# A change to a kernel

A Trainium2 kernel in raw Bass. Each change is traced through the code before it is run; then its result is given, and at the end why.

## The inputs

From the reference program:

~~~python
kernel_name = 'mk_perceiver_d1_seqx_r8_3fe034'
~~~

The reference program's inputs, by name, type and shape:

~~~text
x: float32 [128, 32, 128]
ctx_1024: float32 [128, 257, 128]
mask_BxS_bf1: bool [128, 32]
L0_xattn_attn_norm_w: float32 [2, 128]
L0_xattn_Wq: float32 [2, 128, 1024]
L0_xattn_Wk: float32 [2, 128, 1024]
L0_xattn_Wv: float32 [2, 128, 1024]
L0_xattn_Wo: float32 [2, 1024, 128]
L0_xattn_bo: float32 [2, 128]
L0_xattn_cross_norm_w: float32 [2, 128]
L0_xattn_cWq: float32 [2, 128, 1024]
L0_xattn_cWk: float32 [2, 128, 1024]
L0_xattn_cWv: float32 [2, 128, 1024]
L0_xattn_cWo: float32 [2, 1024, 128]
L0_xattn_cbo: float32 [2, 128]
L0_xattn_ff_norm_w: float32 [2, 128]
L0_xattn_ff_w1: float32 [2, 128, 512]
L0_xattn_ff_b1: float32 [2, 512]
L0_xattn_ff_w2: float32 [2, 512, 128]
L0_xattn_ff_b2: float32 [2, 128]
L0_xattn_norm_out_w: float32 [128]
L0_xattn_proj_w: float32 [128, 128]
L0_xattn_proj_b: float32 [128]
L0_attn_Wq: float32 [128, 128]
L0_attn_Wk: float32 [128, 128]
L0_attn_Wv: float32 [128, 128]
L0_attn_Wo: float32 [128, 128]
L0_ffn_wq: float32 [128, 128]
L0_ffn_bq: float32 [128]
L0_ffn_wk: float32 [128, 128]
L0_ffn_bk: float32 [128]
L0_ffn_wv: float32 [128, 128]
L0_ffn_bv: float32 [128]
L0_ffn_wo: float32 [128, 128]
L0_ffn_bo: float32 [128]
L0_ffn_ln1_g: float32 [128]
L0_ffn_ln1_b: float32 [128]
L0_ffn_ln2_g: float32 [128]
L0_ffn_ln2_b: float32 [128]
L0_ffn_wr: float32 [128, 8]
L0_ffn_w1: float32 [8, 128, 512]
L0_ffn_b1: float32 [8, 512]
L0_ffn_w2: float32 [8, 512, 128]
L0_ffn_b2: float32 [8, 128]
~~~

## The kernel

This version passes the check below. Parts that the changes do not touch are left out, as marked.

~~~python
from contextlib import ExitStack, contextmanager
import numpy as np
import concourse.bass as bass
from concourse import mybir
F32 = mybir.dt.float32
U8 = mybir.dt.uint8
ALU = mybir.AluOpType
ACT = mybir.ActivationFunctionType
AX = mybir.AxisListType
P = 128
B, S, D = 128, 32, 128
BT = P // S
NT = B // BT
LAYERS = 2
NH, DH, ROT = 16, 64, 32
NG = 4
HG = NH // NG
SK = 257
# ... lines 19 to 30 left out
def in_pairs(eng, count, tile):
    with eng.Fori(0, count // 2 - 1) as u:
        tile(2 * u, 0, False)
# ... lines 34 to 39 stand in the diff
    def go(self, ins):
        self.n += 1
        ins.then_inc(self.sem, 1)
    def __call__(self, ins):
        self.go(ins)
        self.eng.wait_ge(self.sem, self.base + self.n)
class Core:
    def __init__(self, nc, dram, stack):
        self.nc, self.dram, self.stack = nc, dram, stack
        self.PS = stack.enter_context(nc.psum_tensor("PS", [P, 8, 512], F32))
        self.X = self.buffer(stack, "X", [P, NT, D])
        self.ident = self.buffer(stack, "ident", [P, P])
# ... lines 52 to 54 left out
        self.rstd = self.buffer(stack, "rstd", [P, NT, 1])
        self.x_tiles = dram["x"].rearrange("(t b) s d -> (b s) t d", b=BT)
    def sem(self, name):
        self.sems.append(self.nc.alloc_semaphore(name=name))
# ... lines 59 to 74 left out
        self.core = core
# ... lines 76 to 107 left out
def build(nc, dram):
    with ExitStack() as top:
        core = Core(nc, dram, top)
# ... lines 111 to 122 left out
        HB = core.buffer(top, "HB", [P, NT, D])
# ... lines 124 to 136 left out
def normalise(core, dst, src, name):
    nc, done = core.nc, core.sem(name)
# ... lines 139 to 145 left out
def heads(width, g):
    per = P // width
    first = g % per + 4 * per * (g // per)
    return range(first, first + 4 * per, per)
def perceiver(core, st):
    nc, dram = core.nc, core.dram
    def buf(name, shape, dt=F32):
        return core.buffer(st, name, shape, dt)
# ... lines 154 to 156 left out
    W = {n: buf("w_" + n, [P, NH * ROT]) for n in ("sqR", "skR", "sqN", "skN", "cqR", "ckR")}
# ... lines 158 to 233 left out
class Rope:
    def __init__(self, nc, step, raw, keep, cos, sin, out, swap):
        self.nc, self.step, self.raw, self.keep, self.cos, self.sin, self.out, self.swap = (
            nc, step, raw, keep, cos, sin, out, swap)
    def first(self):
        self.step.go(self.nc.vector.tensor_tensor(self.keep, self.raw, self.cos, ALU.mult))
        self.step(self.nc.vector.stream_shuffle(self.raw, self.raw, self.swap))
    def second(self):
        self.step(self.nc.vector.tensor_tensor(self.raw, self.raw, self.sin, ALU.mult))
        return self.nc.vector.tensor_tensor(self.out, self.raw, self.keep, ALU.add)
# ... lines 244 to 268 stand in the diff
            SCj = SC.rearrange("p (m j) -> p m j", j=S)
            flat = lambda a: a[:].rearrange("p g n -> p (g n)")
            def per_row(v):
                return v[:].unsqueeze(2).to_broadcast([P, NG * BT, S])
            with nc.Block() as block:
                @block.gpsimd
                def _(pool):
                    nc.gpsimd.memset(QD[:], 0.0).then_inc(s["zeroed"], 1)
                    with pool.Fori(0, NT) as n:
                        pool.wait_ge(s["k_turned"], 2 * n + 2)
                        nc.gpsimd.tensor_copy(allow[:, 0, :], mask_bytes[:, n, :]).then_inc(s["pool_steps"], 1)
                        pool.wait_ge(s["pool_steps"], n + 1)
                        pool.sem_inc(s["held"], 1)
                        nc.gpsimd.tensor_scalar(forbid[:], allow[:], -1.0, BIG, ALU.add,
# ... lines 283 to 291 stand in the diff
                            dve.wait_ge(s["rot_ready"], 2 * n + k + 1)
                            if k == 1:
                                dve.wait_ge(s["q_turned"], n + 1)
                            bc = lambda a: tables[a][:, 0:S].unsqueeze(1).to_broadcast([P, NG * BT, S])
                            rope = Rope(nc, step, view(PS[:, k, :]), view(keep[:]), bc(c), bc(i), view(flat(QR)),
                                        SWAP_HALVES)
                            rope.first()
                            if k == 0:
                                rope.second().then_inc(s["q_turned"], 1)
                                continue
                            step(nc.vector.tensor_tensor(rope.raw, rope.raw, rope.sin, ALU.mult))
                            for pair in range(2):
                                r = slice(64 * pair, 64 * pair + 64)
                                nc.vector.tensor_tensor(K[r, :, pair, :],
# ... lines 306 to 347 stand in the diff
                            nc.scalar.activation(K[r, :, pair, :], PS[r, 3, :].rearrange("p (g n) -> p g n", g=NG),
                                                 ACT.Copy).then_inc(s["k_plain_kept"], 1)
                    def rotated(n):
                        act.wait_ge(s["q_turned"], n + 1)
                        for h in range(HG):
# ... lines 353 to 398 stand in the diff
                                        PS[64 * pair:64 * pair + 64, 4, g * P + b * S:g * P + (b + 1) * S],
# ... lines 400 to 429 stand in the diff
        names = ("h_ready", "hT_ready", "hT_kept", "rot_ready", "q_turned", "q_rot_spread", "q_plain_ready",
                 "q_plain_kept", "ctxT_ready", "ctxT_kept", "last_kept", "k_ready", "k_turned", "scores_ready",
                 "top_ready", "exp_done", "inverse_ready", "pT_ready", "pT_kept", "u_ready", "last_part_ready",
                 "u_normed", "uT_ready", "uT_kept", "out_ready", "x_added", "dve_steps", "zeroed", "held")
        self.sems = {n: core.sem("cross_" + n) for n in names}
        self.sems["ctx_loaded"] = [core.sem(f"cross_ctx_loaded{b}") for b in range(BT)]
    def run(self, W, VO, QK, norm_row, bias_row, tables, last_rows_T):
        core, nc, PS, X, s = self.core, self.core.nc, self.core.PS, self.core.X, self.sems
        NS = BT * NG
        NK = 2 * BT
        KEEP_Q, KEEP_K, ADD = 3, 3, 1
        TILE_STEPS = NK * KEEP_K + KEEP_Q + ADD
        ctx = core.dram["ctx"]
        with ExitStack() as st:
            def buf(name, shape):
                return core.buffer(st, "cross_" + name, shape)
            H, HT = buf("H", [P, D]), buf("HT", [P, P])
# ... lines 447 to 454 left out
            PR = [buf(f"PR{i}", [P, SK]) for i in range(4)]
            PT = [buf(f"PT{i}", [P, 2, P]) for i in range(2)]
            last_part = [buf(f"last_part{i}", [P, D]) for i in range(2)]
            U = [buf(f"U{i}", [P, D]) for i in range(2)]
            UT = buf("UT", [P, NH, BT, S])
            minus_top, total, inverse = buf("minus_top", [P, NS]), buf("total", [P, NS]), buf("inverse", [P, NS])
            def pair(src):
                return tables[src][:].unsqueeze(1).to_broadcast([P, 2, SK])
# ... lines 463 to 474 stand in the diff
                    def load(t, b):
                        row = BT * t + b
                        sp.dma_start(C[b][:], ctx[row, 0:2 * P, :].rearrange("(c p) d -> p c d", p=P))\
# ... lines 478 to 482 left out
                    with sp.Fori(0, NT - 1) as t:
                        for b in range(BT):
                            sp.wait_ge(s["u_normed"], t * NS + NG * (b + 1))
                            load(t + 1, b)
                @block.gpsimd
                def _(pool):
# ... lines 489 to 495 left out
                    def tile(n, parity, first, last):
                        for q in range(NS):
# ... lines 498 to 502 left out
                            pool.wait_ge(s["inverse_ready"], NS * n + q + 1)
                            wait(pool, "u_normed", NS * n + q - 1)
                            pool.sem_inc(s["held"], 1)
                            nc.gpsimd.tensor_scalar(last_part[q % 2][:], last_bc[b][:], PR[q % 4][:, SK - 1:SK],
                                                    inverse[:, q:q + 1], ALU.mult, ALU.mult)\
# ... lines 508 to 514 stand in the diff
                        nc.vector.scalar_tensor_tensor(H[:], X[:, n, :], core.rstd[:, n, :], norm_row[:],
                                                       ALU.mult, ALU.mult).then_inc(s["h_ready"], 1)
                    def key_rope(step, b, half):
                        return Rope(nc, step, PS[:, 0:2, 0:SK], keep[:], pair("cos_k"), pair("sin_k"),
                                    KR[b % 2][:, 2 * half:2 * half + 2, :], SWAP_HALVES)
                    def keys_first(step, n, b, half):
                        dve.wait_ge(s["k_ready"], NK * n + 2 * b + half + 1)
                        wait(dve, "k_turned", NK * n + 2 * b + half)
                        key_rope(step, b, half).first()
                    def keys_second(step, n, b, half):
                        key_rope(step, b, half).second().then_inc(s["k_turned"], 1)
# ... lines 526 to 530 left out
                    def add_out(step, n):
                        dve.wait_ge(s["out_ready"], n + 1)
                        nc.vector.tensor_tensor(X[:, n, :], X[:, n, :], PS[:, 6, 0:D], ALU.add)\
                          .then_inc(s["x_added"], 1)
                        dve.wait_ge(s["x_added"], n + 1)
                        step.go(nc.vector.tensor_tensor(X[:, n, :], X[:, n, :], bias_row[:], ALU.add))
                    def tile(n, parity, first, last):
                        step = Steps(dve, s["dve_steps"], 2 * KEEP_K + KEEP_Q + n * TILE_STEPS - (0 if first else ADD))
                        for q in range(NS + 2 * last):
                            b, g = divmod(q, NG)
                            if q < NS:
                                dve.wait_ge(s["scores_ready"], NS * n + q + 1)
                                nc.vector.tensor_reduce(minus_top[:, q:q + 1], PS[:, 2 + q % 2, 0:SK], AX.X, ALU.max,
                                                        negate=True).then_inc(s["top_ready"], 1)
                                if not (last and b + 1 == BT):
                                    (keys_first, keys_second)[g % 2](step, n, b + 1, g // 2)
                            if (q >= 1 or not first) and q <= NS:
                                r = (q - 1) % NS
                                dve.wait_ge(s["exp_done"], NS * n + q)
                                nc.vector.reciprocal(inverse[:, r:r + 1], total[:, r:r + 1])\
                                  .then_inc(s["inverse_ready"], 1)
                            if q >= 2 or not first:
                                r = (q - 2) % NS
                                dve.wait_ge(s["u_ready"], NS * n + q - 1)
                                dve.wait_ge(s["last_part_ready"], NS * n + q - 1)
                                dve.wait_ge(s["inverse_ready"], NS * n + q - 1)
                                wait(dve, "uT_ready", NS * n + q - 3)
                                nc.vector.scalar_tensor_tensor(U[q % 2][:], PS[:, 5, 0:D], inverse[:, r:r + 1],
                                                               last_part[q % 2][:], ALU.mult,
                                                               ALU.add).then_inc(s["u_normed"], 1)
                            if q == 4 and not last:
                                hidden(n + 1)
                            if q == 4 and not first:
                                add_out(step, n - 1)
                            if q == 8 and not last:
                                dve.wait_ge(s["rot_ready"], n + 2)
                                query_rope(step, 6).first()
                            if q == 9 and not last:
                                query_rope(step, 6).second().then_inc(s["q_turned"], 1)
                        assert step.n == TILE_STEPS - ADD * first - (2 * KEEP_K + KEEP_Q) * last
                    step = Steps(dve, s["dve_steps"], 0)
                    hidden(0)
                    keys_first(step, 0, 0, 0)
                    keys_second(step, 0, 0, 0)
                    dve.wait_ge(s["rot_ready"], 1)
                    query_rope(step, 5).first()
# ... lines 577 to 583 stand in the diff
                    def keep_ctxT(n, b):
                        act.wait_ge(s["ctxT_ready"], BT * n + b + 1)
                        nc.scalar.activation(ctxT[:, b % BT, 0:2 * P], PS[:, 6, 0:2 * P],
                                             ACT.Copy).then_inc(s["ctxT_kept"], 1)
                    def keep_hT(n, bank):
                        act.wait_ge(s["hT_ready"], n + 1)
                        nc.scalar.activation(HT[:], PS[:, bank, 0:P], ACT.Copy).then_inc(s["hT_kept"], 1)
# ... lines 591 to 595 left out
                    def spread(n, parity, h):
                        act.wait_ge(s["q_turned"], n + 1)
# ... lines 598 to 600 left out
                    def tile(n, parity, first, last):
                        for q in range(NS + 3 * last):
                            b, g = divmod(q, NG)
                            if q < NS:
                                act.wait_ge(s["top_ready"], NS * n + q + 1)
                                wait(act, "pT_ready", NS * n + q - 3)
                                wait(act, "last_part_ready", NS * n + q - 3)
                                nc.scalar.activation(PR[q % 4][:], PS[:, 2 + q % 2, 0:SK], ACT.Exp,
                                                     bias=minus_top[:, q:q + 1],
                                                     accum_out=total[:, q:q + 1]).then_inc(s["exp_done"], 1)
                            if (1 <= q or not first) and q <= NS:
                                act.wait_ge(s["pT_ready"], NS * n + q)
                                wait(act, "u_ready", NS * n + q - 2)
                                nc.scalar.activation(PT[(q - 1) % 2][:].rearrange("p c n -> p (c n)"),
                                                     PS[:, 4, 0:2 * P], ACT.Copy).then_inc(s["pT_kept"], 1)
                            if q >= 3 or not first:
                                act.wait_ge(s["uT_ready"], NS * n + q - 2)
# ... lines 618 to 632 left out
                    keep_hT(0, 7)
                    for g in range(NG):
                        keep_plain(0, 0, g, (2, 3, 4, 7)[g])
# ... lines 636 to 642 stand in the diff
                        pe.wait_ge(s["ctx_loaded"][b % BT], 32 * (n + b // BT) + 32)
                        for c in range(2):
                            ins = nc.tensor.transpose(PS[:, 6, c * P:(c + 1) * P], C[b % BT][:, c, :], core.ident[:])
                        ins.then_inc(s["ctxT_ready"], 1)
                    def keys(n, b, half):
                        pe.wait_ge(s["ctxT_kept"], BT * n + b + 1)
                        pe.wait_ge(s["last_kept"], BT * n + b + 1)
                        wait(pe, "k_turned", NK * n + 2 * b + half)
                        for i in range(2):
                            g = 2 * half + i
                            ins = nc.tensor.matmul(PS[:, i, 0:SK], W["ckR"][:, g * P:(g + 1) * P],
                                                   ctxT[:, b % BT, :], start=True, stop=True)
                        ins.then_inc(s["k_ready"], 1)
                    def turn_h(n, bank):
                        pe.wait_ge(s["h_ready"], n + 1)
                        nc.tensor.transpose(PS[:, bank, 0:P], H[:], core.ident[:]).then_inc(s["hT_ready"], 1)
                    def rotary_queries(bank):
# ... lines 660 to 662 left out
                        ins.then_inc(s["rot_ready"], 1)
                    def plain_queries(g, bank):
                        for h in range(HG):
                            ins = nc.tensor.matmul(PS[:, bank, h * P:(h + 1) * P], QK[:, g * HG + h, :], HT[:],
                                                   start=True, stop=True)
                        ins.then_inc(s["q_plain_ready"], 1)
                    def out_tile(n):
                        pe.wait_ge(s["uT_kept"], NS * n + NS)
                        for h in range(NH):
                            ins = nc.tensor.matmul(PS[:, 6, 0:D], UT[:, h].rearrange("p b i -> p (b i)"),
                                                   VO[:, h, :], start=(h == 0), stop=(h == NH - 1))
                        ins.then_inc(s["out_ready"], 1)
                    def bank6(n, q, last):
                        if q == 2:
                            pe.wait_ge(s["q_plain_kept"], NG * n + NG)
                            turn_ctx(n, 2)
                        if q == 3 and not (isinstance(n, int) and n == 0):
                            pe.wait_ge(s["ctxT_kept"], BT * n + 3)
                            out_tile(n - 1)
                        if q == 5 and not last:
                            pe.wait_ge(s["ctxT_kept"], BT * n + 3)
                            wait(pe, "x_added", n)
                            turn_h(n + 1, 6)
                        if q == 6:
                            if last:
                                pe.wait_ge(s["x_added"], n)
                            else:
                                pe.wait_ge(s["hT_kept"], n + 2)
# ... lines 691 to 693 left out
                        if q == 7:
                            pe.wait_ge(s["ctxT_kept"], BT * n + 4)
                            rotary_queries(6)
                        if q == 10:
                            pe.wait_ge(s["q_turned"], n + 2)
# ... lines 699 to 702 left out
                        if q in PLAIN_AT:
                            g = PLAIN_AT.index(q)
                            if g in (0, 3):
                                pe.wait_ge(s["ctxT_kept"], BT * n + (5 if g == 0 else 6))
# ... lines 707 to 709 left out
                    def tile(n, parity, first, last):
                        for q in range(NS + 3 * last):
                            b, g = divmod(q, NG)
                            if q < NS:
# ... lines 714 to 719 left out
                                if g % 2 == 0:
                                    pe.wait_ge(s["k_turned"], NK * n + 2 * b + g // 2 + 1)
                                wait(pe, "exp_done", NS * n + q - 1)
                                out = PS[:, 2 + q % 2, 0:SK]
                                nc.tensor.matmul(out, QN[parity][:, g, b].rearrange("p h i -> p (h i)"),
                                                 ctxT[:, b, :], start=True, stop=False)
                                nc.tensor.matmul(out, QRd[parity][:, g, b].rearrange("p h i -> p (h i)"),
                                                 KR[b % 2][:, g, :], start=False, stop=True)\
                                  .then_inc(s["scores_ready"], 1)
                                if g % 2 == 0 and not (last and b + 1 == BT):
                                    keys(n, b + 1, g // 2)
                                bank6(n, q, last)
                            if (1 <= q or not first) and q <= NS:
                                pe.wait_ge(s["exp_done"], NS * n + q)
                                wait(pe, "pT_kept", NS * n + q - 1)
                                for c in range(2):
                                    ins = nc.tensor.transpose(PS[:, 4, c * P:(c + 1) * P],
                                                              PR[(q - 1) % 4][:, c * P:(c + 1) * P], core.ident[:])
                                ins.then_inc(s["pT_ready"], 1)
                            if (2 <= q or not first) and q <= NS + 1:
                                pe.wait_ge(s["pT_kept"], NS * n + q - 1)
                                wait(pe, "u_normed", NS * n + q - 2)
                                for c in range(2):
                                    ins = nc.tensor.matmul(PS[:, 5, 0:D], PT[q % 2][:, c, :],
                                                           C[(q - 2) % NS // NG][:, c, :], start=(c == 0),
                                                           stop=(c == 1))
                                ins.then_inc(s["u_ready"], 1)
                            if q >= 3 or not first:
                                pe.wait_ge(s["u_normed"], NS * n + q - 2)
                                wait(pe, "uT_kept", NS * n + q - 3)
                                nc.tensor.transpose(PS[:, 7, 0:P], U[(q - 3) % 2][:], core.ident[:])\
                                  .then_inc(s["uT_ready"], 1)
                    pe.wait_ge(s["zeroed"], 2)
                    turn_ctx(0, 0)
                    turn_h(0, 7)
                    keys(0, 0, 0)
                    pe.wait_ge(s["hT_kept"], 1)
                    rotary_queries(5)
                    for g in range(NG):
# ... lines 759 to 765 stand in the diff
    def __init__(self, core):
        self.core = core
        names = ("h_ready", "hT_ready", "hT_kept", "hidden_ready", "gelu_done", "out_ready", "added", "done")
        self.sems = {n: core.sem("ffn_" + n) for n in names}
    def run(self, W1, W2, b1, norm_row, bias_row):
        core, nc, PS, s = self.core, self.core.nc, self.core.PS, self.sems
# ... lines 772 to 774 left out
        with ExitStack() as st:
            H = core.buffer(st, "ffn_H", [P, 4, D])
            HT = core.buffer(st, "ffn_HT", [P, 4 * P])
            G = [core.buffer(st, f"ffn_G{i}", [P, FC, 4 * P]) for i in range(2)]
            with nc.Block() as block:
                @block.vector
                def _(dve):
                    def front(n):
                        for j in range(4):
                            nc.vector.scalar_tensor_tensor(H[:, j, :], X4[:, n, j, :], R4[:, n, j, :], norm_row[:],
                                                           ALU.mult, ALU.mult).then_inc(s["h_ready"], 1)
                        dve.wait_ge(s["hT_ready"], n + 1)
                        nc.vector.tensor_copy(HT[:], PS[:, 0, :]).then_inc(s["hT_kept"], 1)
                    def tile(n, parity, last):
                        if not last:
                            front(n + 1)
                        dve.wait_ge(s["out_ready"], n + 1)
                        nc.vector.tensor_tensor(X4[:, n], X4[:, n], PS[:, 5, :].rearrange("p (j d) -> p j d", j=4),
                                                ALU.add).then_inc(s["added"], 1)
                        dve.wait_ge(s["added"], n + 1)
                        nc.vector.tensor_tensor(X4[:, n], X4[:, n], bias_row[:].unsqueeze(1).to_broadcast([P, 4, D]),
                                                ALU.add).then_inc(s["done"], 1)
# ... lines 797 to 801 left out
                    def tile(n, parity, last):
                        for c in range(FC):
                            act.wait_ge(s["hidden_ready"], FC * n + c + 1)
                            nc.scalar.activation(G[parity][:, c, :], PS[:, 1 + c, :], ACT.Gelu,
                                                 bias=b1[:, c:c + 1]).then_inc(s["gelu_done"], 1)
                    in_pairs(act, NU, tile)
                @block.tensor
                def _(pe):
                    def front(n, first):
                        pe.wait_ge(s["h_ready"], 4 * n + 4)
                        for j in range(4):
                            ins = nc.tensor.transpose(PS[:, 0, j * P:(j + 1) * P], H[:, j, :], core.ident[:])
                        ins.then_inc(s["hT_ready"], 1)
                        pe.wait_ge(s["hT_kept"], n + 1)
                        for c in range(FC):
                            if not first:
                                pe.wait_ge(s["gelu_done"], FC * (n - 1) + c + 1)
                            nc.tensor.matmul(PS[:, 1 + c, :], W1[:, c * P:(c + 1) * P], HT[:],
                                             start=True, stop=True).then_inc(s["hidden_ready"], 1)
                    def tile(n, parity, last):
                        if not last:
                            front(n + 1, False)
                        else:
                            pe.wait_ge(s["added"], n)
                        pe.wait_ge(s["gelu_done"], FC * n + FC)
                        for j in range(4):
                            for c in range(FC):
                                ins = nc.tensor.matmul(PS[:, 5, j * D:(j + 1) * D],
                                                       G[parity][:, c, j * P:(j + 1) * P],
                                                       W2[:, c, :], start=(c == 0), stop=(c == FC - 1))
                        ins.then_inc(s["out_ready"], 1)
                    front(0, True)
                    in_pairs(pe, NU, tile)
def project(core, st, HB):
    nc, PS, dram = core.nc, core.PS, core.dram
# ... lines 837 to 841 left out
    loaded, h_ready, hT_ready, hT_kept, out_ready, added, done = (
        core.sem("proj_" + n) for n in ("loaded", "h_ready", "hT_ready", "hT_kept", "out_ready", "added", "done"))
    H = core.buffer(st, "proj_H", [P, 4, D])
    HT = core.buffer(st, "proj_HT", [P, 4 * P])
    Wp = core.buffer(st, "proj_W", [P, D])
    norm_row, bias_row = core.buffer(st, "proj_norm", [P, D]), core.buffer(st, "proj_bias", [P, D])
# ... lines 848 to 887 left out
class SmallAttention:
    def __init__(self, core, st):
        self.core = core
        buf = lambda name, shape: core.buffer(st, "small_" + name, shape)
# ... lines 892 to 896 left out
        self.H, self.HT = buf("H", [P, D]), buf("HT", [P, P])
# ... lines 898 to 900 left out
        self.PR, self.PT = buf("PR", [P, NG, P]), buf("PT", [P, NG, P])
        self.picked, self.OT = buf("picked", [P, BT, HG, S]), buf("OT", [P, BT, S])
    def run(self, X, rotary):
        core, nc, PS, dram = self.core, self.core.nc, self.core.PS, self.core.dram
# ... lines 905 to 909 left out
        W, rows, tables, H, HT = self.W, self.rows, self.tables, self.H, self.HT
# ... lines 911 to 917 left out
        SC = PS[:, 0:4, 0:P].rearrange("p g (b j) -> p g b j", j=S)
        FRONT_STEPS, BACK_STEPS = (7, 5) if rotary else (3, 6)
        def per_row(v):
            return v[:].unsqueeze(3).to_broadcast([P, NG, BT, S])
        def all_tiles(eng, tile):
            with eng.Fori(0, NT - 1) as n:
                tile(n, False)
            tile(NT - 1, True)
        with nc.Block() as block:
# ... lines 927 to 931 left out
            def _(dve):
                def hidden(step, n):
                    norm = nc.vector.tensor_scalar(H[:], X[:, n, :], core.mean_var[:, n, 0:1], core.rstd[:, n, :],
                                                   ALU.subtract, ALU.mult)
                    if rotary:
                        norm.then_inc(h_ready, 1)
                    else:
                        step(norm)
                        step(nc.vector.tensor_tensor(H[:], H[:], rows["g"][:], ALU.mult))
                        nc.vector.tensor_tensor(H[:], H[:], rows["b"][:], ALU.add).then_inc(h_ready, 1)
                def queries_keys(step, n):
                    view = lambda a: a.rearrange("p (b i) -> p b i", i=S)
                    dve.wait_ge(qkv_ready, n + 1)
                    for k, out in enumerate((self.Q, self.K)):
                        raw = PS[:, 6, k * P:(k + 1) * P]
                        if rotary:
# ... lines 948 to 952 left out
                            done = rope.second()
                        else:
                            done = nc.vector.tensor_scalar(out[:], raw, self.cols[:, k:k + 1],
# ... lines 956 to 1003 left out
            def _(act):
                def keep_hT(n):
                    act.wait_ge(hT_ready, n + 1)
                    nc.scalar.activation(HT[:], PS[:, 4, 0:P], ACT.Copy).then_inc(hT_kept, 1)
                def tile(n, last):
                    if not last:
                        keep_hT(n + 1)
                    act.wait_ge(shifted, n + 1)
                    nc.scalar.activation(SC, SC, ACT.Exp).then_inc(exp_done, 1)
                    act.wait_ge(pT_ready, n + 1)
                    nc.scalar.activation(self.PT[:].rearrange("p g n -> p (g n)"), PS[:, 5, :],
                                         ACT.Copy).then_inc(pT_kept, 1)
# ... lines 1016 to 1018 left out
            def _(pe):
                def front(n):
                    pe.wait_ge(h_ready, n + 1)
                    nc.tensor.transpose(PS[:, 4, 0:P], H[:], core.ident[:]).then_inc(hT_ready, 1)
                    pe.wait_ge(hT_kept, n + 1)
                    nc.tensor.matmul(PS[:, 6, 0:P], W["q"][:], HT[:], start=True, stop=True)
                    nc.tensor.matmul(PS[:, 6, P:2 * P], W["k"][:], HT[:], start=True, stop=True)
                    nc.tensor.matmul(PS[:, 6, 2 * P:3 * P], HT[:], W["v"][:], start=True,
                                     stop=True).then_inc(qkv_ready, 1)
# ... lines 1028 to 1059 left out
def experts(core, st, HB):
    nc, PS, dram, X = core.nc, core.PS, core.dram, core.X
    buf = lambda name, shape: core.buffer(st, "moe_" + name, shape)
# ... lines 1063 to 1069 left out
    H, HT = buf("H", [P, 4, D]), buf("HT", [P, 4 * P])
# ... lines 1071 to 1132 left out
    with nc.Block() as block:
# ... lines 1134 to 1145 left out
            nc.vector.tensor_tensor(E[:], L[:], each(row), ALU.subtract).then_inc(S_("shifted"), 1)
# ... lines 1147 to 1192 left out
        def _(pe):
            pe.wait_ge(S_("masks_ready"), 1)
            for k, m in enumerate((M1, M2)):
                flat = m[:].rearrange("p t e -> p (t e)")
# ... lines 1197 to 1346 left out
def kernel(**inputs):
# ... lines 1348 to 1352 left out
    dram = {n: nc.dram_tensor("in_" + n, a.shape, mybir.dt.from_np(a.dtype), kind="ExternalInput").ap()
            for n, a in arrays.items()}
    dram["out"] = nc.dram_tensor("out", (B, S, D), F32, kind="ExternalOutput").ap()
# ... lines 1356 to 1358 left out
~~~

## The check

Each version is built for the chip and then run in the instruction-level simulator with its race detector on. The run must end, and the outputs must be finite and agree with the reference within bounds. A version can fail by a data race, a semaphore race, a deadlock, NaN or inf, wrong values, a read of memory that it has not written, or a refusal by the build. The simulator fills memory that was never written with NaN and refuses most reads of bytes that still belong to an earlier tile. The race detector takes semaphore waits and drains, with what follows from them, as order. Queue order serves between TensorE's matmuls and transposes, except in the row-tile case below; on another engine it does not order a compute instruction's write after an earlier compute instruction's read, whatever the distance. It also counts as data races, when nothing orders them, two engines on one PSUM bank and 32-partition quadrant, reads included; two matmuls from different row tiles of one tiling mode into one bank and quadrant; and two Pool instructions in which different Q7 cores both read or both write the same 16 partitions, the cores being counted from each operand's start partition. A wait on an engine's compute instruction covers its earlier compute instructions. Most reads of SBUF or PSUM bytes last written under another tensor's name are refused, padding included.

## Change 1, to the kernel above

~~~diff
--- before.py
+++ after.py
@@ -34,6 +34,12 @@
         tile(2 * u + 1, 1, False)
     tile(count - 2, 0, False)
     tile(count - 1, 1, True)
+def in_slots(eng, slot):
+    slot(0, 0, True, False)
+    with eng.Fori(0, NT // 2 - 1) as u:
+        slot(2 * u + 1, 1, False, False)
+        slot(2 * u + 2, 0, False, False)
+    slot(NT - 1, 1, False, True)
 class Steps:
     def __init__(self, eng, sem, base):
         self.eng, self.sem, self.base, self.n = eng, sem, base, 0
@@ -244,25 +250,26 @@
 class SelfAttention:
     def __init__(self, core):
         self.core = core
-        names = ("h_ready", "hT_ready", "hT_kept", "rot_ready", "plain_ready", "q_turned", "k_turned",
+        names = ("h_ready", "hv_ready", "hT_ready", "hT_kept", "rot_ready", "plain_ready", "q_turned", "k_turned",
                  "q_rot_spread", "q_plain_spread", "k_plain_kept", "mask_ready", "scores_ready", "shifted",
                  "exp_done", "probs_ready", "pT_ready", "pT_kept", "uT_ready", "uT_kept", "out_ready", "dve_steps",
                  "pool_steps", "zeroed", "held")
         self.sems = {n: core.sem("self_" + n) for n in names}
     def run(self, W, VO, norm_row, bias_row, tables, mask_bytes):
         core, nc, PS, X, s = self.core, self.core.nc, self.core.PS, self.core.X, self.sems
-        FRONT_STEPS, BACK_STEPS = 6, 7
+        ROPE, SOFTMAX, ADD = 6, 5, 2
         with ExitStack() as st:
             def buf(name, shape):
                 return core.buffer(st, "self_" + name, shape)
-            H = [buf(f"H{i}", [P, D]) for i in range(2)]
+            H, HV = buf("H", [P, D]), buf("HV", [P, D])
             HT = buf("HT", [P, P])
             keep = buf("keep", [P, NG * P])
             QR = buf("QR", [P, NG, P])
             QD, K = buf("QD", [P, NG, 2, BT, 2, S]), buf("K", [P, NG, 2, P])
             allow, forbid = buf("allow", [P, 1, P]), buf("forbid", [P, 1, P])
             top, total, inverse = buf("top", [P, NG * BT]), buf("total", [P, NG * BT]), buf("inverse", [P, NG * BT])
-            PR, PT = buf("PR", [P, NG, P]), buf("PT", [P, NG, P])
+            PR = [buf(f"PR{i}", [P, NG, P]) for i in range(2)]
+            PT = buf("PT", [P, NG, P])
             UT = buf("UT", [P, NH, BT, S])
             SC = PS[:, 4, :]
             SC3 = SC.rearrange("p (g n) -> p g n", g=NG)
@@ -283,9 +290,9 @@
                                                 ALU.mult).then_inc(s["mask_ready"], 1)
                 @block.vector
                 def _(dve):
-                    def hidden(n, parity):
-                        nc.vector.scalar_tensor_tensor(H[parity][:], X[:, n, :], core.rstd[:, n, :], norm_row[:],
-                                                       ALU.mult, ALU.mult).then_inc(s["h_ready"], 1)
+                    def hidden(n, dst, done):
+                        nc.vector.scalar_tensor_tensor(dst[:], X[:, n, :], core.rstd[:, n, :], norm_row[:],
+                                                       ALU.mult, ALU.mult).then_inc(s[done], 1)
                     def turn(step, n):
                         view = lambda a: a.rearrange("p (m i) -> p m i", i=S)
                         for k, (c, i) in enumerate((("cos_q", "sin_q"), ("cos_k", "sin_k"))):
@@ -306,42 +313,50 @@
                                                         PS[r, 1, :].rearrange("p (g n) -> p g n", g=NG),
                                                         keep[r].rearrange("p (g n) -> p g n", g=NG),
                                                         ALU.add).then_inc(s["k_turned"], 1)
-                    def tile(n, parity, last):
+                    def add_out(step, n):
+                        dve.wait_ge(s["out_ready"], n + 1)
+                        step(nc.vector.tensor_tensor(X[:, n, :], X[:, n, :], PS[:, 5, 0:D], ALU.add))
+                        step(nc.vector.tensor_tensor(X[:, n, :], X[:, n, :], bias_row[:], ALU.add))
+                    def slot(m, parity, first, last):
                         if not last:
-                            hidden(n + 1, 1 - parity)
-                        step = Steps(dve, s["dve_steps"], FRONT_STEPS + n * (FRONT_STEPS + BACK_STEPS))
-                        dve.wait_ge(s["scores_ready"], n + 1)
-                        dve.wait_ge(s["mask_ready"], n + 1)
+                            hidden(m + 1, H, "h_ready")
+                        if not first:
+                            hidden(m - 1, HV, "hv_ready")
+                        step = Steps(dve, s["dve_steps"], ROPE + m * (ROPE + SOFTMAX + ADD) - (0 if first else ADD))
+                        dve.wait_ge(s["scores_ready"], m + 1)
+                        dve.wait_ge(s["mask_ready"], m + 1)
                         step(nc.vector.tensor_tensor(SC3, SC3, allow[:].to_broadcast([P, NG, P]), ALU.mult))
                         step(nc.vector.tensor_tensor(SC3, SC3, forbid[:].to_broadcast([P, NG, P]), ALU.add))
                         step(nc.vector.tensor_reduce(top[:], SCj, AX.X, ALU.max))
                         nc.vector.tensor_tensor(SCj, SCj, per_row(top), ALU.subtract).then_inc(s["shifted"], 1)
-                        dve.wait_ge(s["exp_done"], n + 1)
+                        dve.wait_ge(s["exp_done"], m + 1)
                         step(nc.vector.tensor_reduce(total[:], SCj, AX.X, ALU.add))
                         step(nc.vector.reciprocal(inverse[:], total[:]))
-                        nc.vector.tensor_tensor(PR[:].rearrange("p g (b j) -> p (g b) j", j=S), SCj,
+                        nc.vector.tensor_tensor(PR[parity][:].rearrange("p g (b j) -> p (g b) j", j=S), SCj,
                                                 per_row(inverse), ALU.mult).then_inc(s["probs_ready"], 1)
                         if not last:
-                            turn(step, n + 1)
-                        dve.wait_ge(s["out_ready"], n + 1)
-                        step(nc.vector.tensor_tensor(X[:, n, :], X[:, n, :], PS[:, 5, 0:D], ALU.add))
-                        step(nc.vector.tensor_tensor(X[:, n, :], X[:, n, :], bias_row[:], ALU.add))
-                        assert step.n == BACK_STEPS + (0 if last else FRONT_STEPS)
-                    hidden(0, 0)
+                            turn(step, m + 1)
+                        if not first:
+                            add_out(step, m - 1)
+                        assert step.n == SOFTMAX + ROPE * (not last) + ADD * (not first)
+                    hidden(0, H, "h_ready")
                     turn(Steps(dve, s["dve_steps"], 0), 0)
-                    in_pairs(dve, NT, tile)
+                    in_slots(dve, slot)
+                    hidden(NT - 1, HV, "hv_ready")
+                    add_out(Steps(dve, s["dve_steps"], ROPE * NT + SOFTMAX * NT + ADD * (NT - 1)), NT - 1)
                 @block.scalar
                 def _(act):
                     def keep_hT(n):
                         act.wait_ge(s["hT_ready"], n + 1)
                         nc.scalar.activation(HT[:], PS[:, 5, 0:P], ACT.Copy).then_inc(s["hT_kept"], 1)
-                    def plain(n):
+                    def plain_queries(n):
                         act.wait_ge(s["plain_ready"], 2 * n + 1)
                         for x in range(HG):
                             r = slice(32 * x, 32 * x + 32)
                             nc.scalar.activation(QD[r, :, (x // 2 + 1) % 2, :, x % 2, :], PS[r, 2, :].rearrange(
                                 "p (g b i) -> p g b i", g=NG, b=BT), ACT.Copy, scale=DH ** -0.5)\
                               .then_inc(s["q_plain_spread"], 1)
+                    def plain_keys(n):
                         act.wait_ge(s["plain_ready"], 2 * n + 2)
                         for pair in range(2):
                             r = slice(64 * (1 - pair), 64 * (1 - pair) + 64)
@@ -353,46 +368,59 @@
                             r = slice(32 * h, 32 * h + 32)
                             nc.scalar.activation(QD[r, :, h // 2, :, h % 2, :], QR[r].rearrange(
                                 "p g (b i) -> p g b i", b=BT), ACT.Copy).then_inc(s["q_rot_spread"], 1)
-                    def tile(n, parity, last):
-                        if not last:
-                            keep_hT(n + 1)
-                        act.wait_ge(s["shifted"], n + 1)
-                        nc.scalar.activation(SC, SC, ACT.Exp).then_inc(s["exp_done"], 1)
-                        if not last:
-                            plain(n + 1)
+                    def keep_pT(n):
                         act.wait_ge(s["pT_ready"], n + 1)
                         nc.scalar.activation(flat(PT), PS[:, 5, :], ACT.Copy).then_inc(s["pT_kept"], 1)
+                    def keep_uT(n):
                         for b in range(BT):
                             act.wait_ge(s["uT_ready"], BT * n + b + 1)
                             nc.scalar.activation(UT[:, :, b, :], PS[:, 6 + b % 2, :].rearrange("p (h i) -> p h i", i=S),
                                                  ACT.Copy).then_inc(s["uT_kept"], 1)
+                    def slot(m, parity, first, last):
                         if not last:
-                            rotated(n + 1)
+                            keep_hT(m + 1)
+                            plain_queries(m + 1)
+                        act.wait_ge(s["shifted"], m + 1)
+                        nc.scalar.activation(SC, SC, ACT.Exp).then_inc(s["exp_done"], 1)
+                        if not first:
+                            keep_pT(m - 1)
+                        if not last:
+                            plain_keys(m + 1)
+                        if not first:
+                            keep_uT(m - 1)
+                        if not last:
+                            rotated(m + 1)
                     act.wait_ge(s["zeroed"], 1)
                     keep_hT(0)
-                    plain(0)
+                    plain_queries(0)
+                    plain_keys(0)
                     rotated(0)
-                    in_pairs(act, NT, tile)
+                    in_slots(act, slot)
+                    keep_pT(NT - 1)
+                    keep_uT(NT - 1)
                 @block.tensor
                 def _(pe):
-                    def front(n, parity):
+                    def turn_h(n):
                         pe.wait_ge(s["h_ready"], n + 1)
-                        nc.tensor.transpose(PS[:, 5, 0:P], H[parity][:], core.ident[:]).then_inc(s["hT_ready"], 1)
-                        pe.wait_ge(s["hT_kept"], n + 1)
-                        project(2, "sqN", "plain_ready")
-                        project(3, "skN", "plain_ready")
-                        project(0, "sqR", "rot_ready")
+                        nc.tensor.transpose(PS[:, 5, 0:P], H[:], core.ident[:]).then_inc(s["hT_ready"], 1)
                     def project(bank, w, done):
                         for g in range(NG):
                             ins = nc.tensor.matmul(PS[:, bank, g * P:(g + 1) * P], W[w][:, g * P:(g + 1) * P],
                                                    HT[:], start=True, stop=True)
                         ins.then_inc(s[done], 1)
-                    def tile(n, parity, last):
+                    def front(n):
+                        pe.wait_ge(s["hT_kept"], n + 1)
+                        project(2, "sqN", "plain_ready")
+                        project(3, "skN", "plain_ready")
+                        project(0, "sqR", "rot_ready")
+                    def scores(n, last):
                         pe.wait_ge(s["q_plain_spread"], HG * n + HG)
                         pe.wait_ge(s["k_plain_kept"], 2 * n + 2)
                         pe.wait_ge(s["q_rot_spread"], HG * n + HG)
                         pe.wait_ge(s["k_turned"], 2 * n + 2)
                         for g in range(NG):
+                            if g == 2 and not last:
+                                turn_h(n + 1)
                             for pair in range(2):
                                 for b in range(BT):
                                     ins = nc.tensor.matmul(
@@ -400,30 +428,42 @@
                                         QD[:, g, pair, b].rearrange("p h i -> p (h i)"),
                                         K[:, g, pair, b * S:(b + 1) * S], start=True, stop=True)
                         ins.then_inc(s["scores_ready"], 1)
-                        if not last:
-                            front(n + 1, 1 - parity)
+                    def turn_probs(n, parity):
                         pe.wait_ge(s["probs_ready"], n + 1)
                         for g in range(NG):
-                            ins = nc.tensor.transpose(PS[:, 5, g * P:(g + 1) * P], PR[:, g, :], core.ident[:])
+                            ins = nc.tensor.transpose(PS[:, 5, g * P:(g + 1) * P], PR[parity][:, g, :], core.ident[:])
                         ins.then_inc(s["pT_ready"], 1)
-                        if not last:
-                            project(1, "skR", "rot_ready")
+                    def output(n):
+                        pe.wait_ge(s["hv_ready"], n + 1)
                         pe.wait_ge(s["pT_kept"], n + 1)
                         for b in range(BT):
                             if b >= 2:
                                 pe.wait_ge(s["uT_kept"], BT * n + b - 1)
                             r = slice(b * S, (b + 1) * S)
-                            nc.tensor.matmul(PS[:, 6 + b % 2, :], H[parity][r, :], flat(PT)[r],
+                            nc.tensor.matmul(PS[:, 6 + b % 2, :], HV[r, :], flat(PT)[r],
                                              start=True, stop=True).then_inc(s["uT_ready"], 1)
                         pe.wait_ge(s["uT_kept"], BT * n + BT)
                         for h in range(NH):
                             ins = nc.tensor.matmul(PS[:, 5, 0:D], UT[:, h].rearrange("p b i -> p (b i)"), VO[:, h, :],
                                                    start=(h == 0), stop=(h == NH - 1))
                         ins.then_inc(s["out_ready"], 1)
+                    def slot(m, parity, first, last):
+                        scores(m, last)
+                        if not last:
+                            front(m + 1)
+                        if not first:
+                            turn_probs(m - 1, 1 - parity)
+                        if not last:
+                            project(1, "skR", "rot_ready")
+                        if not first:
+                            output(m - 1)
                     pe.wait_ge(s["zeroed"], 1)
-                    front(0, 0)
+                    turn_h(0)
+                    front(0)
                     project(1, "skR", "rot_ready")
-                    in_pairs(pe, NT, tile)
+                    in_slots(pe, slot)
+                    turn_probs(NT - 1, (NT - 1) % 2)
+                    output(NT - 1)
 class CrossAttention:
     def __init__(self, core):
         self.core = core
@@ -463,12 +503,6 @@
             def wait(eng, name, value):
                 if not (isinstance(value, int) and value <= 0):
                     eng.wait_ge(s[name], value)
-            def all_tiles(eng, tile):
-                tile(0, 0, True, False)
-                with eng.Fori(0, NT // 2 - 1) as u:
-                    tile(2 * u + 1, 1, False, False)
-                    tile(2 * u + 2, 0, False, False)
-                tile(NT - 1, 1, False, True)
             with nc.Block() as block:
                 @block.sync
                 def _(sp):
@@ -508,7 +542,7 @@
                               .then_inc(s["last_part_ready"], 1)
                     last_column(0, 0)
                     last_column(0, 1)
-                    all_tiles(pool, tile)
+                    in_slots(pool, tile)
                 @block.vector
                 def _(dve):
                     def hidden(n):
@@ -577,7 +611,7 @@
                     query_rope(step, 5).second().then_inc(s["q_turned"], 1)
                     keys_first(step, 0, 0, 1)
                     keys_second(step, 0, 0, 1)
-                    all_tiles(dve, tile)
+                    in_slots(dve, tile)
                     add_out(step, NT - 1)
                 @block.scalar
                 def _(act):
@@ -636,7 +670,7 @@
                     for h in range(HG):
                         spread(0, 0, h)
                     keep_ctxT(0, 1)
-                    all_tiles(act, tile)
+                    in_slots(act, tile)
                 @block.tensor
                 def _(pe):
                     def turn_ctx(n, b):
@@ -759,7 +793,7 @@
                         plain_queries(g, (2, 3, 4, 7)[g])
                     turn_ctx(0, 1)
                     keys(0, 0, 1)
-                    all_tiles(pe, tile)
+                    in_slots(pe, tile)
                     pe.wait_ge(s["ctxT_kept"], BT * NT)
                     out_tile(NT - 1)
 class FeedForward:
~~~

### Trace

1. The diff in order.
 - `in_slots`: slot 0, then 15 `Fori` trips (slots 1 to 30, as NT = 32), then slot 31.
 - Self sems: adds `hv_ready`.
 - Constants become ROPE 6, SOFTMAX 5, ADD 2.
 - Buffers: `H` and `HV` replace the H pair, and `PR` becomes two.
 - DVE: `hidden` takes a target. `add_out` is split off and runs for tile m-1 in slot m. An epilogue is added.
 - ACT: `plain` is split. `keep_pT`/`keep_uT` run one tile late.
 - PE: `turn_h` moves into `scores` before g == 2. `turn_probs` and `output` run one tile late, on banks 5, 6 and 7. An epilogue is added.
 - Cross: `all_tiles` is replaced by `in_slots` on four engines.

2. Cross attention. The removed `all_tiles` and `in_slots` make the same calls with the same arguments, parities and bounds. The order is unchanged.

3. Step counts.
 - Turn(0) gives 6.
 - Slot 0 has base 6 and adds 5 + 6, reaching 17. Slot 1 has base 6 + 13 - 2 = 17.
 - Slot 31 has base 6 + 403 - 2 = 407 and adds 5 + 2, reaching 414.
 - The epilogue base is 192 + 160 + 62 = 414.
 - The counts agree, and the assert gives 11, 13 and 7 for first, middle and last.

4. Is H overwritten while PE reads it? `hidden(m + 1, H, ...)` in slot m follows `turn_h(m)`, issued inside `scores(m-1)`. DVE met `scores_ready` >= m in slot m-1, and that increment sits on a matmul after the transpose. For slot 0, `turn(0)` waited on `rot_ready`, later than `turn_h(0)`. Ordered.

5. HV. In slot m DVE writes H(m-1), and the earlier reader is `output(m-2)`. `add_out(m-2)` in slot m-1 waited for `out_ready` m-1, so the reads are finished. PE reads HV after `hv_ready` >= m. X tile m-1 is changed only later in that slot, after the out wait. The epilogue `hidden(31, HV)` follows `add_out(30)`. Closed.

6. PR, with m = 2. DVE writes PR[0], last read by `turn_probs(0)` in PE slot 1, and DVE met `out_ready` 1 in its slot 1. The PE parity is `1 - parity` for tile m-1, and `(NT - 1) % 2` = 1 for tile 31, which slot 31 wrote as PR[1]. PT and UT are rewritten by ACT only after `pT_ready` and `uT_ready` of the new tile, both later than `output(m-2)` on PE. Closed.

7. QD and K. `plain_queries(m+1)` waits for `plain_ready` 2m+3, raised after every matmul of `scores(m)`. `plain_keys` waits for 2m+4. The rotated parts pass through `rot_ready` and `q_turned`. QR is rewritten after `scores_ready` m+1, which followed `q_rot_spread`. No overlap with the score reads.

8. Bank 4. `scores(m)` waits `pe.wait_ge(s["k_turned"], 2 * n + 2)`. In DVE slot m-1 `turn(m)` stands behind the `probs_ready` instruction of m-1, the last reader of SC. The mask tiles use the same wait on Pool. Banks 0 to 3 are covered by `k_turned`, `q_plain_spread` and `k_plain_kept`, all taken at the top of `scores(m)`. Banks 6 and 7 are drained by `uT_kept`. Closed.

9. Deadlock, middle slot. PE needs `h_ready` m+2, which DVE gives at slot start after `add_out(m-2)`, whose matmul PE issued in slot m-1. ACT takes hT, plain queries, exp, pT, plain keys, uT and rotated, and none of these waits for PE or DVE work that needs a later ACT step. `turn_probs(m-1)` needs only `probs_ready` m from slot m-1. No cycle.

10. Bank 5 in a middle slot, m = 5. The last use in slot 4 is `output(3)`, read by `add_out(3)` as `PS[:, 5, 0:D]`. PE next writes bank 5 in `turn_h(6)`, behind `h_ready` 7. DVE raises that in slot 5 after `add_out(3)`, so the read is ordered. `hT_kept` 7 precedes `turn_probs(4)`, and `pT_kept` 5 precedes the output matmuls. Closed by `h_ready` and `hT_kept`.

11. Bank 5 in the last slot, m = 31: `if g == 2 and not last:` omits `turn_h`, and `if not last: front(m + 1)` omits the `hT_kept` wait. What then orders `turn_probs(30)` behind `add_out(29)`?
 - PE slot 30 ends with `output(29)`, raising `out_ready` to 30.
 - DVE slot 30 runs softmax(30) (`probs_ready` 31), `turn(31)` (`k_turned` 64), and only then `add_out(29)`, reading bank 5.
 - PE slot 31 waits for `q_plain_spread` 128, `k_plain_kept` 64, `q_rot_spread` 128 and `k_turned` 64, then for `probs_ready` 31.
 - The DVE counts among these are raised before `add_out(29)`, and ACT's counts depend on nothing after it.
 - The transposes into `PS[:, 5, ...]` are therefore unordered with the DVE read.
 The score matmuls between them take time but supply no order.

12. The epilogue repeats the gap without that padding.
 - PE slot 31 ends with `output(30)` (`out_ready` 31).
 - `turn_probs(31)` follows, waiting only for `probs_ready` 32.
 - DVE slot 31 raised `probs_ready` 32 during softmax(31). It then reaches `add_out(30)`, which waits for `out_ready` 31 and reads bank 5.
 - The ACT waits that `output(30)` took (`pT_kept`, `uT_kept`) and its `hv_ready` 31, raised at the start of DVE slot 31, all precede that read.
 When the last output matmul finishes, DVE starts reading bank 5 columns 0 to 127 and PE starts transposing into the same columns. The Trainium skill's PSUM page names a TensorE write against a VectorE read in one bank and quadrant as a collision the hardware does not arbitrate.

13. `output(31)` itself is safe: `hv_ready` 32 comes after `add_out(30)`. That wait stands after the transposes, so it orders the later matmuls and not the write at fault. Space grows by one [P, 512] fp32 buffer, 2 KiB per partition, and one semaphore; the totals stand in omitted lines.

14. Weighing. The slots through 30 are ordered. At the tail, bank 5 is written by TensorE against a VectorE read of the previous output, first in slot 31 and again in the epilogue, where the timing nearly forces the overlap. The missing order holds on every schedule, so the detector should report it before any comparison of values. The forecast is a data race on PSUM bank 5.

Verdict before the run: it fails with a data race (chance of passing: 4 in 100).

### Result

The version failed with a data race.

~~~text
PsumBankConflict: PSUM bank conflict (core 0): PE WRITE(PS) and the earlier DVE READ(PS) both use PSUM bank 5, partitions 0-31, and nothing orders them: the earlier instruction is DVE instruction #753 and engine PE is only synchronized with DVE instructions through #752.
Prior Instruction I-1001 : DVE TensorTensor wait:S[self_out_ready]>=R[DVE_tmp_826] out=[dt.float32@X_set:R[DVE_tmp_935][[4096, 128], [1, 128]]] in=[dt.float32@X_set:R[DVE_tmp_935][[4096, 128], [1, 128]], dt.float32@PS_set+2560:[[4096, 128], [1, 128]]] op=AluOpType.add  update:S[self_dve_steps]++1
Current Instruction I-1527 :  PE Matmult wait:S[self_probs_ready]>=31 out=[dt.float32@PS_set+2560:[[4096, 128], [1, 128]]] in=[dt.float32@ident_set:[[128, 128], [1, 128]], dt.float32@self_PR0_set:[[512, 128], [1, 128]]] start_tensor_calc=True stop_tensor_calc=True is_transpose=True tile_size=(128, 128) tile_position=(0, 0) 
~~~

## Trying a fix

Steps 11 and 12 found this fault. PE's write is the first transpose of `turn_probs(30)`, with `self_probs_ready` >= 31; DVE #753 is the bank 5 read in `add_out(29)`, one past #752. `turn_probs` needs a wait counted after `add_out(n - 1)`; `hv_ready` n + 1 serves slot 31 and the epilogue.

~~~diff
--- before.py
+++ after.py
@@ -430,4 +430,5 @@
                         ins.then_inc(s["scores_ready"], 1)
                     def turn_probs(n, parity):
+                        pe.wait_ge(s["hv_ready"], n + 1)
                         pe.wait_ge(s["probs_ready"], n + 1)
                         for g in range(NG):
@@ -435,5 +436,4 @@
                         ins.then_inc(s["pT_ready"], 1)
                     def output(n):
-                        pe.wait_ge(s["hv_ready"], n + 1)
                         pe.wait_ge(s["pT_kept"], n + 1)
                         for b in range(BT):
~~~

`hidden(n, HV, "hv_ready")` follows `add_out(n - 1)` on DVE, so the earlier wait orders both tail transposes after the bank 5 read. `output(n)` always follows `turn_probs(n)` on PE and keeps its order. Beyond what `k_turned` and `probs_ready` n + 1, for which PE waits anyway, already need, DVE's signal needs only `out_ready` n, raised before `turn_probs(n)`, so no cycle appears. Counts and space stay the same. The remaining risk is a second fault in the delayed ACT or DVE work; a recount of its buffers and banks found none. Chance of passing: 92 in 100.

The patched version passed the check.

The run confirms that moving the `hv_ready` wait from `output` into `turn_probs` removes the reported race and shows no second fault; the patched version was not run on a chip. This is a cure: in slot 31 and the epilogue PE's transposes now follow the DVE read. In every slot from 1 on they also wait for the write of `HV`, which they do not read. The epilogue's order was not tested alone.

## Why change 1 failed

The rule is in the message and the Trainium skill's PSUM page: two engines on one bank and quadrant need an order. The page reports error 1004 and wrong data on overlap, so a chip is exposed; the overlap itself is not run.

Before the change, `front(n + 1, 1 - parity)` was also skipped for the last tile, but `probs_ready` of a tile came after the previous tile's add had read `PS[:, 5, 0:D]`.

The trace in hindsight. The forecast before the first run was right. Step 11 decided it, and the result settles that pair and the tile.

Recounted and holding: step bases 17, 407 and 414; `k_turned` 64; `q_plain_spread` 128; `out_ready` 30 at the end of PE slot 30.

The second place, step 12, the epilogue transpose against `add_out(30)`, follows from the code but its failure is not run, since the checker stopped first; the patched version orders it by `hv_ready` 32. Step 13 already names that count as coming after `add_out(30)`; the repair only takes the wait before the transposes. The space and semaphore totals that step 13 leaves open rest on left-out lines.

To carry over. When a software pipeline delays a consumer by one tile, trace the last slot and the epilogue separately: list each wait of the middle slots that is skipped there, and check that a remaining wait still orders the other engine's earlier access to the shared PSUM bank and quadrant.
